# The graph-convolution pass: stationary operand of the aggregation matmuls widened from 112 to 128 columns, with padded cell buffers and a full-height PSUM accumulator

A Trainium2 kernel in raw Bass, reviewed for correctness before it was run.

## The reference

~~~python
import numpy as np
import jax
import jax.numpy as jnp
def _softmax(x, axis=-1):
    return jax.nn.softmax(x, axis=axis)
def _gelu(x):
    return jax.nn.gelu(x, approximate=True)
def _silu(x):
    return jax.nn.silu(x)
def _sigmoid(x):
    return jax.nn.sigmoid(x)
def _layernorm(x, axis=-1, eps=1e-05):
    m = jnp.mean(x, axis=axis, keepdims=True)
    v = jnp.var(x, axis=axis, keepdims=True)
    return (x - m) / jnp.sqrt(v + eps)
def _scatter_add(tgt, idx, src, axis=0):
    return tgt.at[idx].add(src)
def _segment_sum(src, seg, n):
    return jax.ops.segment_sum(src, seg, n)
kernel_name = 'mk_gnn_resnorm_d4_gnn_r8_47b7a5'
def setup_inputs(seed: int=0):
    np.random.seed(seed)
    _w = jnp.asarray
    def _rec_inputs():
        import jax
        import jax.numpy as jnp
        _gk = jax.random.key(seed)
        x = -0.0005121 + 1.001 * jax.random.normal(jax.random.fold_in(_gk, 1), (12500, 64), jnp.float32)
        _s = jax.random.randint(jax.random.fold_in(_gk, 2), (200000,), 0, 12500, jnp.int32)
        _d = jax.random.randint(jax.random.fold_in(_gk, 3), (200000,), 0, 12500, jnp.int32)
        _loop = jnp.arange(12500, dtype=jnp.int32)
        src = jnp.concatenate([_s, _d, _loop])
        dst = jnp.concatenate([_d, _s, _loop])
        _o = jnp.argsort(dst, stable=True)
        src = src[_o]
        dst = dst[_o]
        edge_attr_32 = 0.000216709 + 1.00012 * jax.random.normal(jax.random.fold_in(_gk, 12), (412500, 32), jnp.float32)
        edge_type_64 = jax.random.randint(jax.random.fold_in(_gk, 14), (412500,), 0, 64, jnp.int32)
        edge_weight1 = jax.random.uniform(jax.random.fold_in(_gk, 15), (412500, 1), jnp.float32, 0.0, 0.999998)
        return (x, src, dst, edge_attr_32, edge_type_64, edge_weight1)
    x, src, dst, edge_attr_32, edge_type_64, edge_weight1 = _rec_inputs()
    def _L0_gnn_setup():
        import jax, jax.numpy as jnp
        import numpy as np
        N_NODES = 6250
        N_EDGES = 200000
        IN_F = 64
        OUT_F = 64
        NUM_RELS = 64
        NUM_BASES = 64
        BN_EPS = 1e-05
        key = jax.random.key(seed)
        ks = jax.random.split(key, 12)
        node_feats = jax.random.normal(ks[0], (N_NODES, IN_F), dtype=jnp.float32)
        src = jax.random.randint(ks[1], (N_EDGES,), 0, N_NODES, dtype=jnp.int32)
        dst = jax.random.randint(ks[2], (N_EDGES,), 0, N_NODES, dtype=jnp.int32)
        etype = jax.random.randint(ks[3], (N_EDGES,), 0, NUM_RELS, dtype=jnp.int32)
        norm = jax.random.uniform(ks[4], (N_EDGES, 1), dtype=jnp.float32)
        basis = jax.random.normal(ks[5], (NUM_BASES, IN_F, OUT_F), dtype=jnp.float32) * (1.0 / np.sqrt(IN_F))
        comp = jax.random.normal(ks[6], (NUM_RELS, NUM_BASES), dtype=jnp.float32) * (1.0 / np.sqrt(NUM_BASES))
        bias = jnp.zeros((OUT_F,), dtype=jnp.float32)
        res_w = jax.random.normal(ks[7], (OUT_F, IN_F), dtype=jnp.float32) * (1.0 / np.sqrt(IN_F))
        res_b = jnp.zeros((OUT_F,), dtype=jnp.float32)
        gamma = jnp.ones((OUT_F,), dtype=jnp.float32)
        beta = jnp.zeros((OUT_F,), dtype=jnp.float32)
        return {'node_feats': node_feats, 'src': src, 'dst': dst, 'etype': etype, 'norm': norm, 'basis': basis, 'comp': comp, 'bias': bias, 'res_w': res_w, 'res_b': res_b, 'gamma': gamma, 'beta': beta}
    _L0_gnn_all = _L0_gnn_setup()
    _L0_gnn_in = {k: v for k, v in _L0_gnn_all.items() if k in ('basis', 'comp', 'bias', 'res_w', 'res_b', 'gamma', 'beta')}
    del _L0_gnn_all
    def _L1_gnn_setup():
        import jax, jax.numpy as jnp
        import numpy as np
        from jax.ops import segment_sum
        N_NODES = 12500
        N_EDGES = 200000
        IN_CH, HIDDEN, OUT_CH = (64, 128, 64)
        def _gcn_prep(edge_index, n_nodes):
            loops = jnp.arange(n_nodes, dtype=edge_index.dtype)
            src = jnp.concatenate([edge_index[0], loops])
            dst = jnp.concatenate([edge_index[1], loops])
            deg = segment_sum(jnp.ones_like(dst, dtype=jnp.float32), dst, num_segments=n_nodes)
            dinv = jax.lax.rsqrt(jnp.maximum(deg, 1.0))
            norm = dinv[src] * dinv[dst]
            return (src, dst, norm)
        def _gcn_conv(h, W, b, src, dst, norm, n_nodes):
            m = h @ W
            agg = segment_sum(m[src] * norm[:, None], dst, num_segments=n_nodes)
            return agg + b
        key = jax.random.key(seed)
        ks = jax.random.split(key, 6)
        x = jax.random.normal(ks[0], (N_NODES, IN_CH), dtype=jnp.float32)
        edge_index = jax.random.randint(ks[1], (2, N_EDGES), 0, N_NODES, dtype=jnp.int32)
        W1 = jax.random.normal(ks[2], (IN_CH, HIDDEN), dtype=jnp.float32) * (1.0 / np.sqrt(IN_CH))
        b1 = jnp.zeros((HIDDEN,), dtype=jnp.float32)
        W2 = jax.random.normal(ks[3], (HIDDEN, OUT_CH), dtype=jnp.float32) * (1.0 / np.sqrt(HIDDEN))
        b2 = jnp.zeros((OUT_CH,), dtype=jnp.float32)
        return {'x': x, 'edge_index': edge_index, 'W1': W1, 'b1': b1, 'W2': W2, 'b2': b2}
    _L1_gnn_all = _L1_gnn_setup()
    _L1_gnn_in = {k: v for k, v in _L1_gnn_all.items() if k in ('W1', 'b1', 'W2', 'b2')}
    del _L1_gnn_all
    def _L2_gnn_setup():
        import jax, jax.numpy as jnp
        import numpy as np
        N_NODES = 6250
        N_EDGES = 100000
        D_NODE = 64
        D_EDGE = 32
        D_HID = 128
        def _mlp(x, W1, b1, W2, b2):
            return jax.nn.relu(x @ W1 + b1) @ W2 + b2
        key = jax.random.key(seed)
        ks = jax.random.split(key, 12)
        inp = {'nodes': jax.random.normal(ks[0], (N_NODES, D_NODE), dtype=jnp.float32), 'row': jax.random.randint(ks[1], (N_EDGES,), 0, N_NODES, dtype=jnp.int32), 'col': jax.random.randint(ks[2], (N_EDGES,), 0, N_NODES, dtype=jnp.int32), 'edge_features': jax.random.normal(ks[3], (N_EDGES, D_EDGE), dtype=jnp.float32)}
        d_in_msg = 2 * D_NODE + D_EDGE
        inp['mW1'] = jax.random.normal(ks[4], (d_in_msg, D_HID), dtype=jnp.float32) / np.sqrt(d_in_msg)
        inp['mb1'] = jnp.zeros((D_HID,), dtype=jnp.float32)
        inp['mW2'] = jax.random.normal(ks[5], (D_HID, D_NODE), dtype=jnp.float32) / np.sqrt(D_HID)
        inp['mb2'] = jnp.zeros((D_NODE,), dtype=jnp.float32)
        d_in_upd = 2 * D_NODE
        inp['uW1'] = jax.random.normal(ks[6], (d_in_upd, D_HID), dtype=jnp.float32) / np.sqrt(d_in_upd)
        inp['ub1'] = jnp.zeros((D_HID,), dtype=jnp.float32)
        inp['uW2'] = jax.random.normal(ks[7], (D_HID, D_NODE), dtype=jnp.float32) / np.sqrt(D_HID)
        inp['ub2'] = jnp.zeros((D_NODE,), dtype=jnp.float32)
        return inp
    _L2_gnn_all = _L2_gnn_setup()
    _L2_gnn_in = {k: v for k, v in _L2_gnn_all.items() if k in ('mW1', 'mb1', 'mW2', 'mb2', 'uW1', 'ub1', 'uW2', 'ub2')}
    del _L2_gnn_all
    def _L3_gnn_setup():
        import jax, jax.numpy as jnp
        import numpy as np
        N_NODES = 12500
        key = jax.random.key(seed)
        k1, k2 = jax.random.split(key)
        x = jax.random.normal(k1, (N_NODES, 64), dtype=jnp.float32)
        edge_index = jax.random.randint(k2, (2, 156250), 0, N_NODES, dtype=jnp.int64)
        return {'x': x, 'edge_index': edge_index}
    _L3_gnn_all = _L3_gnn_setup()
    _L3_gnn_in = {k: v for k, v in _L3_gnn_all.items() if k in ()}
    del _L3_gnn_all
    return {'x': x, 'src': src, 'dst': dst, 'edge_attr_32': edge_attr_32, 'edge_type_64': edge_type_64, 'edge_weight1': edge_weight1, 'L0_gnn_basis': _L0_gnn_in['basis'], 'L0_gnn_comp': _L0_gnn_in['comp'], 'L0_gnn_bias': _L0_gnn_in['bias'], 'L0_gnn_res_w': _L0_gnn_in['res_w'], 'L0_gnn_res_b': _L0_gnn_in['res_b'], 'L0_gnn_gamma': _L0_gnn_in['gamma'], 'L0_gnn_beta': _L0_gnn_in['beta'], 'L1_gnn_W1': _L1_gnn_in['W1'], 'L1_gnn_b1': _L1_gnn_in['b1'], 'L1_gnn_W2': _L1_gnn_in['W2'], 'L1_gnn_b2': _L1_gnn_in['b2'], 'L2_gnn_mW1': _L2_gnn_in['mW1'], 'L2_gnn_mb1': _L2_gnn_in['mb1'], 'L2_gnn_mW2': _L2_gnn_in['mW2'], 'L2_gnn_mb2': _L2_gnn_in['mb2'], 'L2_gnn_uW1': _L2_gnn_in['uW1'], 'L2_gnn_ub1': _L2_gnn_in['ub1'], 'L2_gnn_uW2': _L2_gnn_in['uW2'], 'L2_gnn_ub2': _L2_gnn_in['ub2']}
def reference(x, src, dst, edge_attr_32, edge_type_64, edge_weight1, L0_gnn_basis, L0_gnn_comp, L0_gnn_bias, L0_gnn_res_w, L0_gnn_res_b, L0_gnn_gamma, L0_gnn_beta, L1_gnn_W1, L1_gnn_b1, L1_gnn_W2, L1_gnn_b2, L2_gnn_mW1, L2_gnn_mb1, L2_gnn_mW2, L2_gnn_mb2, L2_gnn_uW1, L2_gnn_ub1, L2_gnn_uW2, L2_gnn_ub2):
    import jax
    import jax.numpy as jnp
    def _L0_gnn_ref(node_feats, src, dst, etype, norm, basis, comp, bias, res_w, res_b, gamma, beta):
        import jax, jax.numpy as jnp
        import numpy as np
        N_NODES = 6250
        N_EDGES = 200000
        IN_F = 64
        OUT_F = 64
        NUM_RELS = 64
        NUM_BASES = 64
        BN_EPS = 1e-05
        N = node_feats.shape[0]
        R = comp.shape[0]
        W = jnp.einsum('rb,bio->rio', comp, basis)
        msg = node_feats[src] * norm
        seg = etype.astype(jnp.int32) * N + dst
        s = jax.ops.segment_sum(msg, seg, num_segments=R * N)
        s = s.reshape(R, N, -1)
        h = jnp.einsum('rni,rio->no', s, W) + bias
        h = jax.nn.relu(h)
        res = jax.nn.relu(node_feats @ res_w.T + res_b)
        y = h + res
        mean = jnp.mean(y, axis=0)
        var = jnp.var(y, axis=0)
        return (y - mean) * jax.lax.rsqrt(var + BN_EPS) * gamma + beta
    def _L1_gnn_ref(x, edge_index, W1, b1, W2, b2):
        import jax, jax.numpy as jnp
        import numpy as np
        from jax.ops import segment_sum
        N_NODES = 12500
        N_EDGES = 200000
        IN_CH, HIDDEN, OUT_CH = (64, 128, 64)
        def _gcn_prep(edge_index, n_nodes):
            loops = jnp.arange(n_nodes, dtype=edge_index.dtype)
            src = jnp.concatenate([edge_index[0], loops])
            dst = jnp.concatenate([edge_index[1], loops])
            deg = segment_sum(jnp.ones_like(dst, dtype=jnp.float32), dst, num_segments=n_nodes)
            dinv = jax.lax.rsqrt(jnp.maximum(deg, 1.0))
            norm = dinv[src] * dinv[dst]
            return (src, dst, norm)
        def _gcn_conv(h, W, b, src, dst, norm, n_nodes):
            m = h @ W
            agg = segment_sum(m[src] * norm[:, None], dst, num_segments=n_nodes)
            return agg + b
        n = x.shape[0]
        src, dst, norm = _gcn_prep(edge_index, n)
        h1 = jax.nn.relu(_gcn_conv(x, W1, b1, src, dst, norm, n))
        h2 = _gcn_conv(h1, W2, b2, src, dst, norm, n)
        return h2
    def _L2_gnn_ref(nodes, row, col, edge_features, mW1, mb1, mW2, mb2, uW1, ub1, uW2, ub2):
        import jax, jax.numpy as jnp
        import numpy as np
        N_NODES = 6250
        N_EDGES = 100000
        D_NODE = 64
        D_EDGE = 32
        D_HID = 128
        def _mlp(x, W1, b1, W2, b2):
            return jax.nn.relu(x @ W1 + b1) @ W2 + b2
        msg_in = jnp.concatenate([nodes[row], nodes[col], edge_features], axis=-1)
        messages = _mlp(msg_in, mW1, mb1, mW2, mb2)
        aggregated = jax.ops.segment_sum(messages, col, num_segments=nodes.shape[0])
        upd_in = jnp.concatenate([nodes, aggregated], axis=-1)
        return _mlp(upd_in, uW1, ub1, uW2, ub2)
    def _L3_gnn_ref(x, edge_index):
        import jax, jax.numpy as jnp
        import numpy as np
        N_NODES = 12500
        col = edge_index[1]
        messages = x[col]
        out = jax.ops.segment_sum(messages, col, num_segments=x.shape[0])
        return out
    edge_index = jnp.stack([src, dst])
    x = _layernorm(x + _L0_gnn_ref(x, src, dst, edge_type_64, edge_weight1, L0_gnn_basis, L0_gnn_comp, L0_gnn_bias, L0_gnn_res_w, L0_gnn_res_b, L0_gnn_gamma, L0_gnn_beta), axis=-1)
    x = _layernorm(x + _L1_gnn_ref(x, edge_index, L1_gnn_W1, L1_gnn_b1, L1_gnn_W2, L1_gnn_b2), axis=-1)
    x = _layernorm(x + _L2_gnn_ref(x, src, dst, edge_attr_32, L2_gnn_mW1, L2_gnn_mb1, L2_gnn_mW2, L2_gnn_mb2, L2_gnn_uW1, L2_gnn_ub1, L2_gnn_uW2, L2_gnn_ub2), axis=-1)
    x = _layernorm(x + _L3_gnn_ref(x, edge_index), axis=-1)
    return x
_drawn_inputs = setup_inputs
def setup_inputs(seed=0):
    import zlib
    import numpy as np
    out = dict(_drawn_inputs(seed))
    spreads = {'L0_gnn_bias': (0.0, 0.8),
     'L0_gnn_res_b': (0.0, 0.733),
     'L0_gnn_gamma': (1.0, 0.2),
     'L0_gnn_beta': (0.0, 0.1),
     'L1_gnn_b1': (0.0, 0.1),
     'L1_gnn_b2': (0.0, 0.1),
     'L2_gnn_mb1': (0.0, 0.1),
     'L2_gnn_mb2': (0.0, 0.1),
     'L2_gnn_ub1': (0.0, 0.8),
     'L2_gnn_ub2': (0.0, 0.791)}
    factors = {}
    for name, (base, spread) in spreads.items():
        noise = np.random.default_rng([zlib.crc32(name.encode()), seed]).standard_normal(out[name].shape)
        drawn = base * np.exp(spread * noise) if base else spread * noise
        out[name] = jnp.asarray(drawn.astype(out[name].dtype))
    for name, factor in factors.items():
        out[name] = (out[name] * factor).astype(out[name].dtype)
    return out
~~~

## The kernel before

This version passed the check below.

Parts that the change does not touch are left out, as marked.

~~~python
import numpy as np
import concourse.bass as bass
from concourse import mybir
from contextlib import ExitStack
F32 = mybir.dt.float32
I32 = mybir.dt.int32
BF16 = mybir.dt.bfloat16
ALU = mybir.AluOpType
ACT = mybir.ActivationFunctionType
AX = mybir.AxisListType
N = 12500
E = 412500
P = 128
NT = 98
NP = NT * P
LAST = N - (NT - 1) * P
K = 26
EB = K * P
NB = 124
NR = 64
NQ = 7
ACCW = NP + P
NPAD = NB * EB - E
FAR = 1 << 20
NCH = NB * K
MW = 4 * K + 1
W = 6
D = 112
HC = 3 * NT
HD = NT // 2 * D
GB = [(0, 7), (7, 7), (14, 6), (20, 6)]
RS = 7 * (W * NT + NT + P)
PC_N = 7
GRP = [(g * 4, min(4, NT - g * 4)) for g in range((NT + 3) // 4)]
EPS = 1e-5
def build(nc, x, xT, meta, dstp, d0, wgt, efT, base, ident, iota, basis, compT, l0v, res_wT,
          W1, l1b1, W2, l1b2, mW1, mb1, mW2, mb2, uW1, ub1, uW2, ub2, out):
    ctx = ExitStack()
    with ctx:
        def sb(name, shape, dt=F32):
            return ctx.enter_context(nc.sbuf_tensor(name, shape, dt))
        def dram(name, shape, dt=F32):
            return nc.dram_tensor(name, shape, dt).ap()
# ... lines 44 to 48 left out
        Ad = dram("Ad", (NP + P, P))
        Aj = [dram(f"Aj{h}", (NB, P, HD), BF16) for h in range(2)]
        idt = sb("idt", [P, P])
        io = sb("io", [P, P])
# ... lines 53 to 55 left out
        X = sb("X", [P, NT * 64])
        Z = sb("Z", [P, NT * 65])
# ... lines 58 to 67 left out
        wC = sb("wC", [P, 512])
        big = sb("big", [P, 4 * K * P])
        G = [big[:, j * K * P:(j + 1) * K * P] for j in range(2)]
        OH = [big[:, (j + 2) * K * P:(j + 3) * K * P] for j in range(2)]
# ... lines 72 to 75 left out
        PT_ = ctx.enter_context(nc.psum_tensor("ps", [P, 4096], F32))
        PS = [PT_[:, 512 * i:512 * (i + 1)] for i in range(8)]
        x3 = X[:, :].rearrange("p (t f) -> p t f", f=64)
        z65 = Z[:, :].rearrange("p (t f) -> p t f", f=65)
        z3 = z65[:, :, 0:64]
        B3 = [big[:, NT * 64 * q:NT * 64 * (q + 1)].rearrange("p (t f) -> p t f", f=64) for q in range(2)]
        def bc_f(v, t=NT, f=64):
            return v.unsqueeze(2).to_broadcast([P, t, f])
        def bc_t(v, t, f):
            return v.unsqueeze(1).to_broadcast([P, t, f])
        DENSE = {}
        def phase(names, body):
# ... lines 88 to 94 left out
            DENSE.update({n: ctx.enter_context(nc.semaphore(n)) for n in names if n not in DENSE})
            with ExitStack() as s:
                body(DENSE, s.enter_context(nc.Block()), s)
        PASS, used = {}, []
        def edge_phase(body, *swdge):
            names = ["sa", "sb", "st", "sv", "su", "sn", "sz", "sl", "sq", "sr", "sx", "sw", "sk",
                     "m0", "m1", "acc", "ix", "pool", "rel", "oh", "mul", "pe",
                     "w", "f0", "f1", "pre", "ag", "hp", "tr", "oT", "hd", "zf", "io", "pw",
                     "pr", "vw", "gb", "cm", "av", "as0", "as1",
                     "b0", "b1", "b2", "b3", "b4", "b5", "b6", "fr", "s1", "s2", "s3", "s4", "s5", "ce", "ct"]
            if PASS:
                with nc.Block() as block:
# ... lines 107 to 110 left out
            else:
                PASS.update({n: ctx.enter_context(nc.semaphore("p_" + n)) for n in names})
            with ExitStack() as s:
                own = {n: ctx.enter_context(nc.semaphore(f"p{len(used)}_{n}")) for n in ("sg", "sh", "sc") + swdge}
                used.append(own)
                body(PASS | own, s.enter_context(nc.Block()), s)
        def chain(eng, sem):
            n = [0]
# ... lines 119 to 126 left out
        def setup(sm, block, s):
            bas = big[0:64, 0:8192].rearrange("b (i o) -> b o i", o=64)
            cT = OH[1][0:64, 0:64]
            @block.sync
            def _(e):
                for h in range(2):
                    e.dma_start(big[0:64, 4096 * h:4096 * (h + 1)], basis).then_inc(sm["w"], 16)
                loads = [(pcol[:, :], iota[0:1, :].rearrange("a b -> b a")), (X[:, :], x), (idt[:, :], ident),
                         (io[:, :], iota), (basei[:, :], base.to_broadcast([P, NB + 1]))]
# ... lines 136 to 161 left out
        def ytab(sm, block, s):
            def loc(name, shape, dt=F32):
                return s.enter_context(nc.sbuf_tensor(name, shape, dt))
# ... lines 165 to 169 left out
            R = [loc(f"R{q}", [P, 4096], BF16) for q in range(3)]
            st = [OH[0], G[0], OH[1], G[1]]
            Wt = [big[:, c * 512:(c + 1) * 512].rearrange("p (r o) -> p r o", o=8) for c in range(8)]
            R3 = [R[q][:, :].rearrange("p (r o) -> p r o", o=64) for q in range(3)]
            da, di = acc[:, 0:NCH], acc[:, NCH:2 * NCH].bitcast(I32)
# ... lines 175 to 177 left out
            H = 2048
            LO, HI = slice(0, 64), slice(64, P)
# ... lines 180 to 303 left out
        def typed_pass(sm, block, s):
            table = Yd.rearrange("n (r o) -> (n r) o", o=64)
            def loc(name, shape, dt=F32):
                return s.enter_context(nc.sbuf_tensor(name, shape, dt))
            gv = [big[:, 1690 * j:1690 * (j + 1)].rearrange("p (k f) -> p k f", f=65) for j in range(2)]
            ohf = big[:, 3380:3380 + K * P]
            oh = ohf.rearrange("p (k n) -> p k n", n=P)
            aj = [Z[:, 0:NT * D // 2].bitcast(BF16), big[:, 6708:6708 + NT * D // 2].bitcast(BF16)]
            aw = [a.rearrange("p (c d) -> p c d", d=D) for a in aj]
            ring = [loc(f"ring{j}", [P, RS], BF16) for j in range(2)]
# ... lines 314 to 325 left out
            def sync(e):
# ... lines 327 to 331 left out
                with e.Fori(0, NB // 2 - 1, 1) as i:
                    for j in range(2):
                        b = 2 * i + j
                        e.wait_ge(sm["pr"], b + 1)
                        load(b + 2, j)
                        e.wait_ge(sm["av"], K * b + (K + 2))
                        for h in range(2):
                            e.dma_start(Aj[h][b], aj[j][:, HD * h:HD * (h + 1)]).then_inc(sm[f"as{j}"], 16)
                for j in range(2):
                    b = NB - 2 + j
                    if j == 0:
                        e.wait_ge(sm["pr"], NB - 1)
                        load(NB, 0)
                    e.wait_ge(sm["av"], K * b + (K + 2))
                    for h in range(2):
                        e.dma_start(Aj[h][b], aj[j][:, HD * h:HD * (h + 1)]).then_inc(sm[f"as{j}"], 16)
                for j in range(2):
                    e.wait_ge(sm[f"m{j}"], 32 * (NB // 2 + 1 - j))
                    e.wait_ge(sm[f"as{j}"], 32 * (NB // 2 + 1))
            def gpsimd(e):
                with e.Fori(0, NB // 2, 1) as i:
                    for j in range(2):
                        e.wait_ge(sm["pe"], 2 * i + j + 1)
                        e.wait_ge(sm["ix"], 2 * i + j + 1)
                        e.sem_inc(sm["pool"], 1)
                        for k in range(K):
                            e.indirect_dma_start(
                                gv[j][:, k, 0:64], None, table,
                                bass.IndirectOffsetOnAxis(ap=ix[j][:, k:k + 1], axis=0)).then_inc(sm[f"g{j}"], 16)
            def vector(e):
                for h in range(W * NT // P + 1):
                    n = min(P, W * NT - P * h)
                    nc.vector.tensor_scalar(iof[:, P * h:P * h + n], io[:, 0:n], float(P * h), None,
                                            ALU.add).then_inc(sm["io"], 1)
                for j in range(2):
                    nc.vector.memset(gv[j][:, :, 64:65], 1.0)
                    nc.vector.memset(ring[j][:, :], 0.0)
                    nc.vector.memset(aj[j], 0.0).then_inc(sm["io"], 1)
                def prep(b, j, n):
                    e.wait_ge(sm[f"m{j}"], 32 * n)
                    nc.vector.scalar_tensor_tensor(out=ix[j][:, :], in0=mt[j][:, 0:K], scalar=float(NR),
                                                   in1=mt[j][:, K:2 * K], op0=ALU.mult, op1=ALU.add).then_inc(sm["ix"], 1)
                    nc.vector.tensor_copy(pw[j], wg[j][:, :])
                    nc.vector.tensor_scalar(cl[j][:, 0:K], mt[j][:, 0:K], 7, None, ALU.logical_shift_right)
                    nc.vector.tensor_scalar(cl[j][:, K:2 * K], mt[j][:, 0:K], P - 1, None, ALU.bitwise_and)
                    nc.vector.tensor_tensor(vw[j][:, 0:K], mt[j][:, 2 * K:3 * K], mt[j][:, 3 * K:4 * K], ALU.subtract)
                    nc.vector.tensor_tensor(vw[j][:, K:2 * K], mt[j][:, 3 * K + 1:4 * K + 1], mt[j][:, 2 * K:3 * K],
                                            ALU.subtract)
                    nc.vector.tensor_scalar(rl[j][:, :], mt[j][:, 2 * K:4 * K + 1], basef[:, bass.ds(b, 1)], None,
                                            ALU.subtract).then_inc(sm["pr"], 1)
                    e.wait_ge(sm["pr"], b + 1)
                    nc.vector.scalar_tensor_tensor(out=two(vw[j][:, :]), in0=two(vw[j][:, :]), scalar=float(NT),
                                                   in1=bc_t(cl[j][:, 0:K], 2, K), op0=ALU.mult,
                                                   op1=ALU.add).then_inc(sm["vw"], 1)
                def group(b, j, g, first):
                    k0, n = GB[g]
                    r, k = g % 2, slice(k0, k0 + n)
                    if g:
                        e.wait_ge(sm["cm"], K * b + (GB[g - 1][0] + 1))
                    elif not first:
                        e.wait_ge(sm["cm"], K * b - (K - GB[3][0] - 1))
                    nc.vector.tensor_tensor(one[r][:, 0:n, :], bc_t(iof, n, W * NT), bc_f(vw[j][:, k], n, W * NT),
                                            ALU.is_equal)
                    nc.vector.tensor_tensor(oex[r][:, 0:n, :], bc_t(iof[:, 0:NT], n, NT),
                                            bc_f(vw[j][:, K + k0:K + k0 + n], n, NT), ALU.is_equal)
                    nc.vector.tensor_tensor(olo[r][:, 0:n, :], bc_t(iof[:, 0:P], n, P),
                                            bc_f(cl[j][:, K + k0:K + k0 + n], n, P), ALU.is_equal).then_inc(sm["gb"], 1)
                def add(b, j):
                    at = e.value_load(basei[0:1, bass.ds(b, 1)], min_val=0, max_val=N)
                    e.wait_ge(sm["pe"], b + 3)
                    e.wait_ge(sm["acc"], b + 2)
                    dst = acc[0:65, bass.ds(at, P)]
                    nc.vector.tensor_tensor(dst, dst, PS[j][0:65, 0:P], ALU.add).then_inc(sm["acc"], 1)
                def part(b, j, i, first):
                    e.wait_ge(sm["vw"], b + 1)
                    group(b, j, 0, first)
                    e.wait_ge(sm["av"], K * b + 2)
                    if not first:
                        e.wait_ge(sm["mul"], b)
                        e.wait_ge(sm["oh"], b)
                        e.wait_ge(sm["gb"], 4 * b)
                    prep(b + 1, 1 - j, i + 1 + j)
                    group(b, j, 1, first)
                    e.wait_ge(sm["pe"], b + 2)
                    nc.vector.tensor_tensor(oh, bc_t(iof[:, 0:P], K, P), bc_f(rl[j][:, 0:K], K, P),
                                            ALU.is_equal).then_inc(sm["oh"], 1)
                    group(b, j, 2, first)
                    if not first:
                        add(b - 1, 1 - j)
                    group(b, j, 3, first)
                    e.wait_ge(sm[f"g{j}"], 16 * K * i + 16 * K)
                    nc.vector.tensor_tensor(gv[j][:, :, 0:64], gv[j][:, :, 0:64], bc_f(pw[j], K, 64),
                                            ALU.mult).then_inc(sm["mul"], 1)
                e.sem_inc(sm["acc"], 2)
                e.wait_ge(sm["io"], W * NT // P + 3)
                prep(0, 0, 1)
                part(0, 0, 0, True)
                with e.Fori(0, NB // 2 - 1, 1) as i:
                    for j in (1, 0):
                        part(2 * i + 2 - j, j, i + 1 - j, False)
                part(NB - 1, 1, NB // 2 - 1, False)
                add(NB - 1, 1)
            def tensor(e):
                e.sem_inc(sm["pe"], 2)
                with e.Fori(0, NB // 2, 1) as i:
                    for j in range(2):
                        b = 2 * i + j
                        for g, (k0, n) in enumerate(GB):
                            e.wait_ge(sm["gb"], 4 * b + g + 1)
                            r = g % 2
                            for c in range(n):
                                k = k0 + c
                                q = 2 + 2 * (k % 2)
                                e.wait_ge(sm["av"], K * b + (k + 1))
                                nc.tensor.matmul(PS[q][:, 0:HC], olo[r][:, c, :], one[r][:, c, 0:HC], start=True, stop=False)
                                nc.tensor.matmul(PS[q + 1][:, 0:HC], olo[r][:, c, :], one[r][:, c, HC:2 * HC],
                                                 start=True, stop=True)
                                pr, pc = (r, c - 1) if c else (1 - r, GB[g - 1][1] - 1)
                                nc.tensor.matmul(PS[q][:, 0:NT], olo[pr][:, pc, :], oex[pr][:, pc, :],
                                                 start=False, stop=True).then_inc(sm["cm"], 1)
                        e.wait_ge(sm["mul"], b + 1)
                        e.wait_ge(sm["oh"], b + 1)
                        e.wait_ge(sm["acc"], b + 1)
                        for k in range(K):
                            last = nc.tensor.matmul(PS[j][0:65, 0:P], gv[j][:, k, :], oh[:, k, :],
                                                    start=(k == 0), stop=(k == K - 1))
                        last.then_inc(sm["pe"], 1)
            def scalar(e):
                e.sem_inc(sm["av"], 2)
                e.sem_inc(sm["as0"], 32)
                e.sem_inc(sm["as1"], 32)
                with e.Fori(0, NB // 2, 1) as i:
                    for j in range(2):
                        b = 2 * i + j
                        e.wait_ge(sm["vw"], b + 1)
                        e.wait_ge(sm[f"as{j}"], 32 * i + 32)
                        with e.Fori(0, K // 2, 1) as h:
                            for c in range(2):
                                at = e.value_load(rl[j][0:1, bass.ds(2 * h + (K + c), 1)], min_val=0, max_val=D - W)
                                e.wait_ge(sm["cm"], K * b + 2 * h + (c + 1))
                                e.wait_ge(sm["av"], K * b + 2 * h + (c + 2))
                                nc.scalar.activation(aw[j][:, :, bass.ds(at, W)].rearrange("p c (u d) -> p c u d", u=2),
                                                     cell[c], ACT.Copy).then_inc(sm["av"], 1)
            choose(sm, block, {"sync": sync, "gpsimd": gpsimd, "vector": vector, "tensor": tensor, "scalar": scalar},
                   general(sm, table, True, False))
        def conv(table, tag):
            def body(sm, block, s):
                wz = big[:, 0:NT * 96].bitcast(BF16).rearrange("p (t f) -> p t f", f=192)
                buf = [big[:, NT * 96:NT * 96 + HD // 2].bitcast(BF16),
                       s.enter_context(nc.sbuf_tensor(f"cb{tag}0", [P, HD], BF16))[:, :],
                       s.enter_context(nc.sbuf_tensor(f"cb{tag}1", [P, HD], BF16))[:, :],
                       Z[:, 0:HD // 2].bitcast(BF16)]
                cells = [v.rearrange("p (c d) -> p c d", d=D) for v in buf]
                tt = [s.enter_context(nc.sbuf_tensor(f"ct{tag}{j}", [P, 64], F32)) for j in range(2)]
                mk = s.enter_context(nc.sbuf_tensor(f"cm{tag}", [P, NB], F32))
                pa = [PS[j][0:D, 0:192] for j in range(2)]
                pt = [PS[2 + j][0:64, 0:D] for j in range(2)]
                def load(e, h):
                    with e.Fori(0, NB // 2, 1) as i:
                        for j in range(2):
                            u = 2 * j + h
                            e.wait_ge(sm["fr"], 4 * i + (u + 1))
                            e.dma_start(buf[u], Aj[h][2 * i + j]).then_inc(sm[f"b{u}"], 16)
                def sync(e):
                    load(e, 0)
                def scalar(e):
                    for c in range(PC_N + 2):
                        if c < PC_N:
                            nc.scalar.activation(wz[:, PC[c], 0:64], z3[:, PC[c], :], ACT.Copy).then_inc(sm["s1"], 1)
                        if 1 <= c <= PC_N:
                            e.wait_ge(sm["s2"], c)
                            nc.scalar.activation(wz[:, PC[c - 1], 64:128], z3[:, PC[c - 1], :], ACT.Copy).then_inc(sm["s3"], 1)
                        if c >= 2:
                            e.wait_ge(sm["s4"], c - 1)
                            nc.scalar.activation(wz[:, PC[c - 2], 128:192], z3[:, PC[c - 2], :],
                                                 ACT.Copy).then_inc(sm["s5"], 1)
                    load(e, 1)
                def vector(e):
                    e.sem_inc(sm["ce"], 5)
                    e.sem_inc(sm["ct"], 1)
                    nc.vector.tensor_tensor(mk[:, :], basef[:, 1:NB + 1], basef[:, 0:NB], ALU.subtract).then_inc(sm["ct"], 1)
                    e.wait_ge(sm["ct"], 2)
                    nc.vector.tensor_scalar(mk[:, :], mk[:, :], pcol[:, :], None, ALU.is_gt).then_inc(sm["ce"], 1)
                    for c in range(PC_N + 1):
                        if c < PC_N:
                            e.wait_ge(sm["s1"], c + 1)
                            nc.vector.tensor_tensor(z3[:, PC[c], :], z3[:, PC[c], :], wz[:, PC[c], 0:64],
                                                    ALU.subtract).then_inc(sm["s2"], 1)
                        if c:
                            e.wait_ge(sm["s3"], c)
                            nc.vector.tensor_tensor(z3[:, PC[c - 1], :], z3[:, PC[c - 1], :], wz[:, PC[c - 1], 64:128],
                                                    ALU.subtract).then_inc(sm["s4"], 1)
                    def add(b, j):
                        at = e.value_load(basei[0:1, bass.ds(b, 1)], min_val=0, max_val=N)
                        e.wait_ge(sm["tr"], b + 3)
                        e.wait_ge(sm["ct"], b + 2)
                        dst = acc[0:64, bass.ds(at, D)]
                        nc.vector.tensor_tensor(dst, dst, pt[j], ALU.add).then_inc(sm["ct"], 1)
                    def part(b, j, first):
                        if not first:
                            add(b - 1, 1 - j)
                        m = mk[0:D, bass.ds(b, 1)]
                        t = tt[j][0:D, :]
                        e.wait_ge(sm["tr"], b + 1)
                        e.wait_ge(sm["fr"], 2 * b + 6)
                        e.wait_ge(sm["ce"], 3 * b + 6)
                        nc.vector.tensor_scalar(t, pa[j][:, 0:64], m, None, ALU.mult).then_inc(sm["ce"], 1)
                        for q in (1, 2):
                            e.wait_ge(sm["ce"], 3 * b + (6 + q))
                            nc.vector.scalar_tensor_tensor(out=t, in0=pa[j][:, 64 * q:64 * q + 64], scalar=m, in1=t,
                                                           op0=ALU.mult, op1=ALU.add).then_inc(sm["ce"], 1)
                    part(0, 0, True)
                    with e.Fori(0, NB // 2 - 1, 1) as i:
                        part(2 * i + 1, 1, False)
                        part(2 * i + 2, 0, False)
                    part(NB - 1, 1, False)
                    add(NB - 1, 1)
                def tensor(e):
                    e.sem_inc(sm["tr"], 2)
                    e.sem_inc(sm["fr"], 3)
                    e.wait_ge(sm["s5"], PC_N)
                    e.sem_inc(sm["fr"], 1)
                    def turn(b, j):
                        e.wait_ge(sm["ce"], 3 * b + 9)
                        e.wait_ge(sm["ct"], b + 1)
                        nc.tensor.matmul(pt[j], tt[j][0:D, :], idt[0:D, 0:D], start=True, stop=True).then_inc(sm["tr"], 1)
                    def part(b, j, i, first):
                        e.wait_ge(sm["ce"], 3 * b + 3)
                        for h in range(2):
                            e.wait_ge(sm[f"b{2 * j + h}"], 16 * i + 16)
                            for c in range(NT // 2):
                                t = NT // 2 * h + c
                                last = nc.tensor.matmul(pa[j], cells[2 * j + h][:, c, :], wz[:, t, :],
                                                        start=(t == 0), stop=(t == NT - 1))
                            last.then_inc(sm["fr"], 1)
                            if h == 0 and not first:
                                turn(b - 1, 1 - j)
                    part(0, 0, 0, True)
                    with e.Fori(0, NB // 2 - 1, 1) as i:
                        part(2 * i + 1, 1, i, False)
                        part(2 * i + 2, 0, i + 1, False)
                    part(NB - 1, 1, NB // 2 - 1, False)
                    turn(NB - 1, 1)
                choose(sm, block, {"sync": sync, "vector": vector, "tensor": tensor, "scalar": scalar},
                       general(sm, table, False, False))
            return body
        def choose(sm, block, fast, slow):
            engines = {"sync": block.sync, "gpsimd": block.gpsimd, "vector": block.vector,
                       "tensor": block.tensor, "scalar": block.scalar}
            for name in engines:
                def run(e, name=name):
                    v = e.value_load(flagi[0:1, 0:1], min_val=0, max_val=NB * EB)
                    with e.If(v == 0):
                        if name in fast:
                            fast[name](e)
                    with e.Else():
                        if name in slow:
                            slow[name](e)
                engines[name](run)
        def general(sm, table, typed, wide):
            F = P if wide else 65 if typed else 64
            FG = P if wide else 64
            L = 11 if wide else 9
            msg, cur, Qg, new = (G[0][:, P * q:P * (q + 1)] for q in range(4))
            S, LT, dB, tmp = (G[1][:, P * q:P * (q + 1)] for q in range(4))
            dF, wS, cN, oF, efc, back = (G[1][:, 600:601], G[1][:, 601:602], G[1][:, 602:603], G[1][:, 603:604],
                                         G[1][0:32, 640:768], G[1][:, 768:896])
            mI, iS, iD, iO = (G[1][:, 610 + 4 * q:611 + 4 * q + 2 * (q == 0)].bitcast(I32) for q in range(4))
            zero = OH[0][:, 0:3168]
            def chunks(e, f):
                with e.Fori(0, NB, 1) as b:
                    with e.Fori(0, K, 1) as k:
                        f(b, k, b * K + k)
            def tiles(e, f):
                with e.Fori(0, NT, 1) as t:
                    f(t)
            def sync(e):
                e.wait_ge(sm["sz"], 1)
                for q in range(4):
                    e.dma_start(Ad.rearrange("(p a) f -> p (a f)", p=P)[:, 3168 * q:3168 * (q + 1)], zero).then_inc(sm["sw"], 16)
                if wide:
                    e.dma_start(wA[0:32, 0:128], mW1[128:160, :]).then_inc(sm["sw"], 16)
                else:
                    e.sem_inc(sm["sw"], 16)
                def f(b, k, c):
                    e.wait_ge(sm["sk"], c + 1)
                    e.dma_start(mI, meta[b][:, 0:3 * K].rearrange("p (s k) -> p s k", k=K)[:, :, bass.ds(k, 1)],
                                allow_slow_non_contiguous=True).then_inc(sm["sa"], 16)
                    e.dma_start(wS, wgt[b][:, bass.ds(k, 1)], allow_slow_non_contiguous=True).then_inc(sm["sa"], 16)
                    e.dma_start(efc, efT[b, bass.ds(k, 1)].rearrange("a f n -> (a f) n")).then_inc(sm["sa"], 16)
                chunks(e, f)
                e.wait_ge(sm["sk"], NB * K + 1)
                def g(t):
                    e.wait_ge(sm["sx"], t + 1)
                    e.dma_start(back, Ad[bass.ds(t * P, P), :]).then_inc(sm["sl"], 16)
                tiles(e, g)
                e.wait_ge(sm["sl"], NT * 16)
            def gpsimd(e):
                e.sem_inc(sm["sk"], 1)
                e.wait_ge(sm["sw"], 16 * 5)
                e.wait_ge(sm["sx"], 1)
                def f(b, k, c):
                    e.wait_ge(sm["sb"], c + 1)
                    e.sem_inc(sm["sq"], 1)
                    e.indirect_dma_start(msg[:, 0:FG], None, table,
                                         bass.IndirectOffsetOnAxis(ap=iS, axis=0)).then_inc(sm["sg"], 16)
                    e.indirect_dma_start(cur, None, Ad, bass.IndirectOffsetOnAxis(ap=iD, axis=0)).then_inc(sm["sh"], 16)
                    if wide:
                        e.indirect_dma_start(Qg, None, Qd, bass.IndirectOffsetOnAxis(ap=iD, axis=0)).then_inc(sm["si"], 16)
                    e.wait_ge(sm["sn"], c + 1)
                    e.sem_inc(sm["sq"], 1)
                    e.indirect_dma_start(Ad, bass.IndirectOffsetOnAxis(ap=iO, axis=0), new, None).then_inc(sm["sc"], 16)
                    e.wait_ge(sm["sc"], c * 16 + 16)
                    e.sem_inc(sm["sk"], 1)
                chunks(e, f)
            def tensor(e):
                def f(b, k, c):
                    e.wait_ge(sm["sb"], c + 1)
                    if wide:
                        e.wait_ge(sm["sa"], c * 48 + 48)
                        nc.tensor.matmul(PS[1][:, 0:P], efc, wA[0:32, 0:128], start=True, stop=True)
                    nc.tensor.transpose(PS[0][:, 0:P], dB, idt[:, :]).then_inc(sm["st"], 1)
                    if wide or typed:
                        e.wait_ge(sm["sv"], c + 1)
                    else:
                        e.wait_ge(sm["sg"], c * 16 + 16)
                        e.wait_ge(sm["sr"], c * L + L)
                    nc.tensor.matmul(PS[2][:, 0:P], S, msg, start=True, stop=True).then_inc(sm["su"], 1)
                if wide:
                    e.wait_ge(sm["sw"], 16 * 5)
                chunks(e, f)
                def g(t):
                    e.wait_ge(sm["sl"], t * 16 + 16)
                    nc.tensor.transpose(PS[3][:, 0:P], back, idt[:, :]).then_inc(sm["st"], 1)
                tiles(e, g)
            def vector(e):
                ready = chain(e, sm["sz"])
                ready(nc.vector.memset(zero, 0.0))
                ready(nc.vector.memset(msg, 0.0))
                if typed:
                    ready(nc.vector.memset(msg[:, 64:65], 1.0))
                ready(nc.vector.tensor_scalar(LT, io[:, :], pcol[:, :], None, ALU.is_lt))
                e.sem_inc(sm["sx"], 1)
                def f(b, k, c):
                    n = [0]
                    def link(ins):
                        n[0] += 1
                        ins.then_inc(sm["sr"], 1)
                        e.wait_ge(sm["sr"], c * L + n[0])
                    e.wait_ge(sm["sa"], c * 48 + 48)
                    if typed:
                        nc.vector.scalar_tensor_tensor(out=iS, in0=mI[:, 0:1], scalar=float(NR), in1=mI[:, 1:2],
                                                       op0=ALU.mult, op1=ALU.add)
                    else:
                        nc.vector.tensor_copy(iS, mI[:, 0:1])
                    link(nc.vector.tensor_scalar(dF, mI[:, 2:3], float(NP), None, ALU.min))
                    link(nc.vector.tensor_copy(iD, dF))
                    nc.vector.tensor_copy(dB, dF.to_broadcast([P, P])).then_inc(sm["sb"], 1)
                    e.wait_ge(sm["st"], c + 1)
                    link(nc.vector.tensor_scalar(S, PS[0][:, 0:P], dF, None, ALU.is_equal))
                    link(nc.vector.tensor_tensor(tmp, S, LT, ALU.mult))
                    link(nc.vector.tensor_reduce(cN, tmp, AX.X, ALU.add))
                    link(nc.vector.tensor_scalar(cN, cN, 0.0, None, ALU.is_gt))
                    link(nc.vector.scalar_tensor_tensor(out=oF, in0=pcol[:, :], scalar=float(NP), in1=dF,
                                                        op0=ALU.add, op1=ALU.subtract))
                    link(nc.vector.tensor_tensor(oF, oF, cN, ALU.mult))
                    link(nc.vector.tensor_tensor(iO, oF, dF, ALU.add))
                    for g in ("sg", "sh", "si") if wide else ("sg", "sh"):
                        e.wait_ge(sm[g], c * 16 + 16)
                    if wide:
                        link(nc.vector.tensor_tensor(tmp, msg, Qg, ALU.add))
                        link(nc.vector.tensor_tensor(tmp, PS[1][:, 0:P], tmp, ALU.add))
                        nc.vector.tensor_scalar(msg, tmp, 0.0, None, ALU.max).then_inc(sm["sv"], 1)
                    elif typed:
                        nc.vector.tensor_scalar(msg[:, 0:64], msg[:, 0:64], wS, None, ALU.mult).then_inc(sm["sv"], 1)
                    assert n[0] == L, n[0]
                    e.wait_ge(sm["su"], c + 1)
                    nc.vector.tensor_tensor(new, cur, PS[2][:, 0:P], ALU.add).then_inc(sm["sn"], 1)
# ... lines 710 to 716 left out
        PT = 14
        NPC = NT // PT
        PC = [slice(p * PT, (p + 1) * PT) for p in range(NPC)]
        ON_POOL = 2
# ... lines 721 to 741 left out
        def dense0(sm, block, s):
            xt = OH[0][:, 0:1536].rearrange("p (a n) -> p a n", a=3)
            tb = OH[1][:, 0:1536].rearrange("p (a n) -> p a n", a=6)
            PA, PR = (0, 1, 2), (3, 6, 7)
# ... lines 746 to 748 left out
            NG = len(GRP)
# ... lines 750 to 897 left out
        def dense1(sm, block, s):
            hT = [OH[1][:, 512 * q:512 * q + 512] for q in range(2)]
            d2 = OH[0][:, 0:NT]
            NG = len(GRP)
# ... lines 902 to 972 left out
        def dense1b(sm, block, s):
            xT2 = [wB[:, :], wC[:, :]]
            pq = [G[0][:, 1024 * q:1024 * q + 1024].rearrange("p (t f) -> p t f", f=256) for q in range(3)]
            sq3 = big[:, 3200:3200 + NT * 64].rearrange("p (t f) -> p t f", f=64)
            NG = len(GRP)
            @block.sync
# ... lines 979 to 1085 left out
        def wide(sm, block, s):
            oh = [OH[j][:, :].rearrange("p (k n) -> p k n", n=P) for j in range(2)]
            gv = [G[j][:, :].rearrange("p (k n) -> p k n", n=P) for j in range(2)]
            ef = [s.enter_context(nc.sbuf_tensor(f"ef{j}", [P, K * P], F32)) for j in range(2)]
            qw = [s.enter_context(nc.sbuf_tensor(f"qw{j}", [P, P], F32)) for j in range(2)]
            hid = Z[:, 0:1536].rearrange("p (a n) -> p a n", a=3)
            oT = Z[:, 1536:2560].rearrange("p (a n) -> p a n", a=2)
            CH = [list(range(4 * q, min(4 * q + 4, K))) for q in range(NQ)]
            FW = 32
            def sync(e):
                e.wait_ge(sm["zf"], 3)
                e.dma_start(wA[0:32, 0:128], mW1[128:160, :]).then_inc(sm["w"], 16)
                def load(b, j):
# ... lines 1099 to 1121 left out
            def vector(e):
                e.sem_inc(sm["acc"], 2)
                nc.vector.tensor_copy(PS[7][:, 0:P], io[:, :]).then_inc(sm["io"], 1)
                for v in (wA[:, 0:128], ef[0][:, :], ef[1][:, :]):
                    nc.vector.memset(v, 0.0).then_inc(sm["zf"], 1)
                def prep(b, j, n):
                    e.wait_ge(sm[f"m{j}"], 16 * n)
# ... lines 1129 to 1204 left out
        def dense2(sm, block, s):
# ... lines 1206 to 1213 left out
            NG = len(GRP)
# ... lines 1215 to 1385 left out
"efT": ef.reshape(NB + 1, K, P, 32).transpose(0, 1, 3, 2),
        "base": base,
        "ident": np.eye(P, dtype=np.float32),
        "iota": np.tile(np.arange(P, dtype=np.float32), (P, 1)),
# ... lines 1390 to 1408 left out
    for name, a in arrays.items():
        a = np.ascontiguousarray(a)
        feed[f"in_{name}"] = a
        args[name] = nc.dram_tensor(f"in_{name}", a.shape, mybir.dt.from_np(a.dtype), kind="ExternalInput").ap()
    args["out"] = nc.dram_tensor("out_0", (P, NT, 64), F32, kind="ExternalOutput").ap()
# ... lines 1414 to 1418 left out
~~~

## The change

Each aggregation matmul in `conv` now loads a full 128-column stationary operand instead of 112, so that the fast weight load can apply. The operand is a 128-wide window starting at cell `c` of a loaded half, so it also covers the first 16 columns of the next cell. The accumulator takes 128 partitions, of which the vector engine still uses only the first `D`. Each buffer gains 16 columns, zeroed once, so that the last window of a half stays inside written memory.

~~~diff
--- before.py
+++ after.py
@@ -476,23 +476,23 @@
                    general(sm, table, True, False))
         def conv(table, tag):
             def body(sm, block, s):
                 wz = big[:, 0:NT * 96].bitcast(BF16).rearrange("p (t f) -> p t f", f=192)
-                buf = [big[:, NT * 96:NT * 96 + HD // 2].bitcast(BF16),
-                       s.enter_context(nc.sbuf_tensor(f"cb{tag}0", [P, HD], BF16))[:, :],
-                       s.enter_context(nc.sbuf_tensor(f"cb{tag}1", [P, HD], BF16))[:, :],
-                       Z[:, 0:HD // 2].bitcast(BF16)]
-                cells = [v.rearrange("p (c d) -> p c d", d=D) for v in buf]
+                HB = HD + P - D
+                buf = [big[:, NT * 96:NT * 96 + HB // 2].bitcast(BF16),
+                       s.enter_context(nc.sbuf_tensor(f"cb{tag}0", [P, HB], BF16))[:, :],
+                       s.enter_context(nc.sbuf_tensor(f"cb{tag}1", [P, HB], BF16))[:, :],
+                       Z[:, 0:HB // 2].bitcast(BF16)]
                 tt = [s.enter_context(nc.sbuf_tensor(f"ct{tag}{j}", [P, 64], F32)) for j in range(2)]
                 mk = s.enter_context(nc.sbuf_tensor(f"cm{tag}", [P, NB], F32))
-                pa = [PS[j][0:D, 0:192] for j in range(2)]
+                pa = [PS[j][:, 0:192] for j in range(2)]
                 pt = [PS[2 + j][0:64, 0:D] for j in range(2)]
                 def load(e, h):
                     with e.Fori(0, NB // 2, 1) as i:
                         for j in range(2):
                             u = 2 * j + h
                             e.wait_ge(sm["fr"], 4 * i + (u + 1))
-                            e.dma_start(buf[u], Aj[h][2 * i + j]).then_inc(sm[f"b{u}"], 16)
+                            e.dma_start(buf[u][:, 0:HD], Aj[h][2 * i + j]).then_inc(sm[f"b{u}"], 16)
                 def sync(e):
                     load(e, 0)
                 def scalar(e):
                     for c in range(PC_N + 2):
@@ -520,8 +520,11 @@
                         if c:
                             e.wait_ge(sm["s3"], c)
                             nc.vector.tensor_tensor(z3[:, PC[c - 1], :], z3[:, PC[c - 1], :], wz[:, PC[c - 1], 64:128],
                                                     ALU.subtract).then_inc(sm["s4"], 1)
+                    e.wait_ge(sm["s5"], PC_N)
+                    for u in range(4):
+                        nc.vector.memset(buf[u][:, HD:HB], 0.0).then_inc(sm["zf"], 1)
                     def add(b, j):
                         at = e.value_load(basei[0:1, bass.ds(b, 1)], min_val=0, max_val=N)
                         e.wait_ge(sm["tr"], b + 3)
                         e.wait_ge(sm["ct"], b + 2)
@@ -534,12 +537,12 @@
                         t = tt[j][0:D, :]
                         e.wait_ge(sm["tr"], b + 1)
                         e.wait_ge(sm["fr"], 2 * b + 6)
                         e.wait_ge(sm["ce"], 3 * b + 6)
-                        nc.vector.tensor_scalar(t, pa[j][:, 0:64], m, None, ALU.mult).then_inc(sm["ce"], 1)
+                        nc.vector.tensor_scalar(t, pa[j][0:D, 0:64], m, None, ALU.mult).then_inc(sm["ce"], 1)
                         for q in (1, 2):
                             e.wait_ge(sm["ce"], 3 * b + (6 + q))
-                            nc.vector.scalar_tensor_tensor(out=t, in0=pa[j][:, 64 * q:64 * q + 64], scalar=m, in1=t,
+                            nc.vector.scalar_tensor_tensor(out=t, in0=pa[j][0:D, 64 * q:64 * q + 64], scalar=m, in1=t,
                                                            op0=ALU.mult, op1=ALU.add).then_inc(sm["ce"], 1)
                     part(0, 0, True)
                     with e.Fori(0, NB // 2 - 1, 1) as i:
                         part(2 * i + 1, 1, False)
@@ -550,8 +553,9 @@
                     e.sem_inc(sm["tr"], 2)
                     e.sem_inc(sm["fr"], 3)
                     e.wait_ge(sm["s5"], PC_N)
                     e.sem_inc(sm["fr"], 1)
+                    e.wait_ge(sm["zf"], 4)
                     def turn(b, j):
                         e.wait_ge(sm["ce"], 3 * b + 9)
                         e.wait_ge(sm["ct"], b + 1)
                         nc.tensor.matmul(pt[j], tt[j][0:D, :], idt[0:D, 0:D], start=True, stop=True).then_inc(sm["tr"], 1)
@@ -560,9 +564,9 @@
                         for h in range(2):
                             e.wait_ge(sm[f"b{2 * j + h}"], 16 * i + 16)
                             for c in range(NT // 2):
                                 t = NT // 2 * h + c
-                                last = nc.tensor.matmul(pa[j], cells[2 * j + h][:, c, :], wz[:, t, :],
+                                last = nc.tensor.matmul(pa[j], buf[2 * j + h][:, D * c:D * c + P], wz[:, t, :],
                                                         start=(t == 0), stop=(t == NT - 1))
                             last.then_inc(sm["fr"], 1)
                             if h == 0 and not first:
                                 turn(b - 1, 1 - j)
~~~

## The check

The check is the build for the chip, then a run in the instruction-level simulator with its race detector on. The run must end, and the outputs must be finite and agree with the reference within bounds. The ways it can end:

A. it passes
B. a data race: two accesses to the same memory (SBUF, PSUM or DRAM) that nothing orders, a PSUM bank conflict among them
C. a semaphore race: a wait that different increments can meet, or an increment or clear that is not ordered with a wait and can change what the wait sees
D. deadlock or hang: instructions wait on each other for ever, whether the build finds the cycle, the simulator stops, or the run times out
E. NaN or inf turns up in an output or on the way
F. wrong values: finite, but they differ from the reference by more than the check allows
G. a read of memory that was never written or still holds another tile's data, or an access out of bounds
H. the build refuses the kernel: no space, an operand or instruction that the hardware rules do not allow, or a check of the builder such as low-precision accumulation
I. the chip stops the program with an error

## The review, before the run

**Bounds of the windows.** `HD` is 49·112 = 5488 and `HB` is 5488 + 16 = 5504. The last window starts at 112·48 = 5376 and ends at 5504, exactly `HB`. Every earlier window ends inside the loaded half.

**Values.** Output row m is the product with stationary column m, so rows 0..111 equal the old ones. Rows 112..127 hold sums from the next cell or from the zero tail. Every reader now slices `pa[j][0:D, ...]`, and `mk[0:D]`, `tt[j][0:D, :]` and the turn are unchanged. The spare rows are never read.

**Uninitialised reads.** The DMA fills `buf[u][:, 0:HD]` and the memset fills `buf[u][:, HD:HB]` for all four `u`. Tensor executes `e.wait_ge(sm["zf"], 4)` before its first matmul, and four memsets give exactly 4. The DMA never touches the tail, so one memset lasts all 62 trips.

**Memset against the split of Z.** `buf[3]` is `Z[:, 0:2752]`, and its tail is fp32 columns 2744..2751, inside `z3` for t = 42. Scalar reads it three times and vector rewrites it twice. Vector waits `s5 >= PC_N`, that is 7. Each `s5` activation waits on `s4`, so all reads and rewrites have completed. These columns hold a spent remainder by then, and column 64 of a row (42·65 + 64 = 2794) is not hit.

**Memset against big.** `wz` ends at 9408. `buf[0]` runs from 9408 to 12160, below 13312. The eight extra fp32 columns touch no other buffer of the fast branch. A value kept there from before the pass and needed after it would be lost, but the old buffer already overwrote everything just below.

**DMA against memset.** The byte ranges are disjoint: bytes 0..10975 against 10976..11007 per partition. The tail starts on a 4-byte boundary.

**Reuse of the buffers.** `fr` reaches 4 after `s5`, then rises once per half. The load of trip i into `buf[u]` waits for 4i + u + 1, so the half that used it has finished. The widened windows stay within one half, so this protocol still covers them.

**PSUM.** `pa[j]` still lies in bank j, 192 fp32 columns wide. Partitions 0..111 already touched all four quadrants, so the zero region is the same. Tensor waits `ce >= 3b+3` before it rewrites the bank. `pt` stays in banks 2 and 3.

**Deadlock.** Scalar's split needs `s2` and `s4` from vector, both issued before the new wait on `s5`. Tensor raises `fr` to 4 before it waits for `zf`. No cycle appears.

**Semaphore `zf`.** It is in the shared `names` list and `wide` waits on it for 3. Two conv passes would leave it high if it were not cleared. The lines at the start of `edge_phase` under `if PASS:` are not shown. Other shared names such as `acc` and `io` restart from zero in several passes, so a clear of the whole set is strongly implied.

**Space.** Each of the two allocated buffers grows by 32 bytes per partition. The pass needs about 23 KB of local space, while `wide` takes 26,624 bytes for `ef` plus 1,024 for `qw` on the same base.

**Operands.** The 128-column bf16 stationary operand is legal, with starts at multiples of 224 bytes. The Trainium skill's TensorE page gives 128 weights and a non-fp32 dtype as the trigger for fast weight load, which matches the aim. `cells` has no user left in the code shown.

**Least trust:** the unseen clearing of `zf` between passes.

Chances: A 93%, B 2%, C 1.5%, D 0.5%, E 0.5%, F 1%, G 0.5%, H 1%, I 0%.

Forecast: A

## The result

The version passed the check. It also gave the right result on a Trainium2 chip.

## An earlier try

An earlier version of this change produced NaN or inf:

~~~text
NonfiniteError: big has 3 nan elements, 0.018310546875%
~~~

From that version to this one:

~~~diff
--- before.py
+++ after.py
@@ -502,33 +502,34 @@
                             e.wait_ge(sm["s2"], c)
                             nc.scalar.activation(wz[:, PC[c - 1], 64:128], z3[:, PC[c - 1], :], ACT.Copy).then_inc(sm["s3"], 1)
                         if c >= 2:
                             e.wait_ge(sm["s4"], c - 1)
                             nc.scalar.activation(wz[:, PC[c - 2], 128:192], z3[:, PC[c - 2], :],
                                                  ACT.Copy).then_inc(sm["s5"], 1)
                     load(e, 1)
                 def vector(e):
                     e.sem_inc(sm["ce"], 5)
-                    for u in (1, 2):
-                        nc.vector.memset(buf[u][:, HD:HB], 0.0)
                     e.sem_inc(sm["ct"], 1)
                     nc.vector.tensor_tensor(mk[:, :], basef[:, 1:NB + 1], basef[:, 0:NB], ALU.subtract).then_inc(sm["ct"], 1)
                     e.wait_ge(sm["ct"], 2)
                     nc.vector.tensor_scalar(mk[:, :], mk[:, :], pcol[:, :], None, ALU.is_gt).then_inc(sm["ce"], 1)
                     for c in range(PC_N + 1):
                         if c < PC_N:
                             e.wait_ge(sm["s1"], c + 1)
                             nc.vector.tensor_tensor(z3[:, PC[c], :], z3[:, PC[c], :], wz[:, PC[c], 0:64],
                                                     ALU.subtract).then_inc(sm["s2"], 1)
                         if c:
                             e.wait_ge(sm["s3"], c)
                             nc.vector.tensor_tensor(z3[:, PC[c - 1], :], z3[:, PC[c - 1], :], wz[:, PC[c - 1], 64:128],
                                                     ALU.subtract).then_inc(sm["s4"], 1)
+                    e.wait_ge(sm["s5"], PC_N)
+                    for u in range(4):
+                        nc.vector.memset(buf[u][:, HD:HB], 0.0).then_inc(sm["zf"], 1)
                     def add(b, j):
                         at = e.value_load(basei[0:1, bass.ds(b, 1)], min_val=0, max_val=N)
                         e.wait_ge(sm["tr"], b + 3)
                         e.wait_ge(sm["ct"], b + 2)
                         dst = acc[0:64, bass.ds(at, D)]
                         nc.vector.tensor_tensor(dst, dst, pt[j], ALU.add).then_inc(sm["ct"], 1)
                     def part(b, j, first):
                         if not first:
                             add(b - 1, 1 - j)
@@ -547,18 +548,19 @@
                         part(2 * i + 1, 1, False)
                         part(2 * i + 2, 0, False)
                     part(NB - 1, 1, False)
                     add(NB - 1, 1)
                 def tensor(e):
                     e.sem_inc(sm["tr"], 2)
                     e.sem_inc(sm["fr"], 3)
                     e.wait_ge(sm["s5"], PC_N)
                     e.sem_inc(sm["fr"], 1)
+                    e.wait_ge(sm["zf"], 4)
                     def turn(b, j):
                         e.wait_ge(sm["ce"], 3 * b + 9)
                         e.wait_ge(sm["ct"], b + 1)
                         nc.tensor.matmul(pt[j], tt[j][0:D, :], idt[0:D, 0:D], start=True, stop=True).then_inc(sm["tr"], 1)
                     def part(b, j, i, first):
                         e.wait_ge(sm["ce"], 3 * b + 3)
                         for h in range(2):
                             e.wait_ge(sm[f"b{2 * j + h}"], 16 * i + 16)
                             for c in range(NT // 2):
~~~

## Which parts matter

Each of these was run through the same check:

- the change without its part at lines 494 to 494 (from `e.dma_start(buf[u], Aj[h][2 * i + j]).then_inc(sm[f"b{u}"], 16)`) of the kernel before: was refused by the build ("AssertionError: in_.size() = 702464, out.size() = 704512 in_.shape = (128, 5488), out.shape = (128, 5504) /   line 594, in choose: engines[name](run) /   line 590, in run: fast[name](e)")
- the change without its part at lines 524 to 524 (from `def add(b, j):`) of the kernel before: deadlocked ("DeadlockException: Deadlock detected! / simulate(): machine quiescent with 5 timeline(s) still parked — deadlock: /   core 0 I-10196: parked on SemWait { wait: SyncWait { sync_type: semaphore, id: 96, ant_name: Some("barrier_Pool_Activation_PE_DVE_SP_gather"), wait_mode: sem_ge_imm, wait_value: Some(4), wait_reg: None }, receive_overhead_ns: 8 }")
- the change without its part at lines 538 to 541 (from `nc.vector.tensor_scalar(t, pa[j][:, 0:64], m, None, ALU.mult).then_inc`) of the kernel before: was refused by the build ("AssertionError: tensor_scalar partition size mismatch: AP[0] has 112 partitions, AP[1] has 128 partitions /   line 594, in choose: engines[name](run) /   line 590, in run: fast[name](e)")

## Why

**The 16 tail columns decide the case.** The new operand is `buf[2 * j + h][:, D * c:D * c + P]`. For the last cell of a half it runs from 112·48 = 5376 to 5504, while `e.dma_start(buf[u][:, 0:HD], Aj[h][2 * i + j])` writes only the first 5488 columns. Columns 5488 to 5503 must be made finite by something else.

The final version does so with `for u in range(4): nc.vector.memset(buf[u][:, HD:HB], 0.0)`. The DMA never writes there, so one memset serves every trip.

**The earlier try shows the cost of a partial cover.** It cleared only `for u in (1, 2):`, the two buffers allocated for the pass. `buf[0]`, a bf16 view of `big`, and `buf[3]`, a bf16 view of `Z`, kept whatever lay there.

The run stopped with `big has 3 nan elements, 0.018310546875%`. Three elements at that share make 16,384, which is 128 by 128: one stationary window.

Three NaNs among 2048 tail elements do not look like unwritten memory, which would be NaN throughout. They fit old fp32 words read as bf16, where the low half of a word can hold any bit pattern. Which phase left those words is not settled.

**Unused rows do not excuse unsafe inputs.** Tail column m of the operand feeds only output row m of 112 to 127. Vector reads `pa[j][0:D, ...]`, so those rows reach no result. The check still stopped on the operand.

**Clearing `buf[3]` needs the right moment.** Its tail is fp32 columns 2744 to 2751 of `Z`, which are features 14 to 21 of tile 42 in `z3`. Cleared before the split, it would destroy live features, and the split's subtractions would write there again (not run).

`e.wait_ge(sm["s5"], PC_N)` puts the memsets after the seventh third-part copy. Each of those copies waits on `s4`, so the split no longer reads or writes these columns. They then hold a spent remainder.

**Order towards the matmuls.** Each memset raises `zf` by one, and tensor executes `e.wait_ge(sm["zf"], 4)` before `part(0, 0, 0, True)`. The count is exact.

With the memset part left out and tensor's wait kept, the run deadlocked. In code order, tensor raises `fr` to 4 and then stops at `zf`, before its first matmul. Vector passes its split and stops in its first `part` at `fr >= 6`. Sync and scalar stop in their second loop trip at `fr >= 5` and `fr >= 6`. All of them wait on tensor, and tensor waits on increments that no code issues. The quoted parked instruction is a barrier wait; the message does not say which engine holds it.

**Shapes.** With the old DMA destination the build refused 704,512 elements against 702,464. With the old vector slices it refused 112 partitions against 128. Neither slip could have reached the simulator.

**PSUM.** `pa[j]` stays in bank j. Its old 112 partitions already reached into all four quadrants, so `start=True` clears the same region. Tensor waits on `ce` before it rewrites the bank, as before.

**Not settled.** Whether and how `zf` is cleared between passes stands in lines left out. Other shared names such as `fr` must also restart from zero, which supports a clear. No message states which branch ran, but the change does not touch the `general` branch, so the deadlock without the memsets shows that the fast branch was taken in that run. No timing is shown.

## On a chip

The result states that this version also gave the right result on a Trainium2 chip, so correctness is not left to the simulator alone. Whether the wider operand is faster is open: the Trainium skill's TensorE page says that fast weight load is on for 128 weights of a non-fp32 dtype, but no timing was shown.

## The review in hindsight

The forecast was right. The deciding step was under "Uninitialised reads": "The DMA fills `buf[u][:, 0:HD]` and the memset fills `buf[u][:, HD:HB]` for all four `u`", together with the exact count of four on `zf`. That is the place where the earlier try failed, since it covered only two of the four buffers.

The check of `Z` with real numbers, t = 42 and the `s5` wait, closed the other half: the memset had to come after the split. The run that lost its memsets shows that tensor's wait on `zf` is met by them alone; it does not test the order argued under "Deadlock", which the passing run supports.

One thing was left unsaid. The review noted that the spare rows are never read, but not that NaN in the spare operand columns would fail the check all the same. The forecast did not depend on it, because the tails were shown to be written.

## What to carry to other kernels

When an operand is widened past the loaded data, list every buffer that can stand behind it, views of shared storage included, and find the write that fills the extra columns in each one. Output rows that nobody reads do not make their inputs harmless under such a check: the earlier try stopped on three NaNs in the operand. Where the padding lies in a view of live data, place the clear after the last use of that data, and let the consumer wait for the exact number of clears, on a semaphore checked to start from zero; a wait whose increments are missing deadlocks.
